# A change to a kernel

A Trainium2 kernel in raw Bass. Each change is traced through the code before it is run; then its result is given, and at the end why.

## The inputs

From the reference program:

~~~python
kernel_name = 'mk_prb_d2_jaxref_r4_60d1b3'
~~~

The reference program's inputs, by name, type and shape:

~~~text
L0_attn_x: float32 [2, 2048, 256]
L0_attn_W_z: float32 [256, 256]
L0_attn_W_params: float32 [96, 256]
L0_attn_conv_w: float32 [256, 1, 4]
L0_attn_W_dt: float32 [256, 64]
L0_attn_b_dt: float32 [256]
L0_attn_A_log: float32 [256, 16]
L0_attn_D: float32 [256]
L0_attn_W_out: float32 [256, 256]
L0_ffn_controller: float32 [256, 16, 4]
L0_ffn_f1: float32 [256, 16, 4, 64]
L0_ffn_f2: float32 [16, 4, 64, 256]
L0_ffn_bias: float32 [16, 4, 64]
L1_attn_fw_Win: float32 [256, 1024]
L1_attn_fw_convw: float32 [512, 4]
L1_attn_fw_convb: float32 [512]
L1_attn_fw_Wx: float32 [512, 48]
L1_attn_fw_Wdt: float32 [16, 512]
L1_attn_fw_bdt: float32 [512]
L1_attn_fw_Alog: float32 [512, 16]
L1_attn_fw_D: float32 [512]
L1_attn_fw_Wout: float32 [512, 256]
L1_attn_bw_Win: float32 [256, 1024]
L1_attn_bw_convw: float32 [512, 4]
L1_attn_bw_convb: float32 [512]
L1_attn_bw_Wx: float32 [512, 48]
L1_attn_bw_Wdt: float32 [16, 512]
L1_attn_bw_bdt: float32 [512]
L1_attn_bw_Alog: float32 [512, 16]
L1_attn_bw_D: float32 [512]
L1_attn_bw_Wout: float32 [512, 256]
L1_attn_fwn_w: float32 [256]
L1_attn_fwn_b: float32 [256]
L1_attn_fin_w: float32 [256]
L1_attn_fin_b: float32 [256]
L1_attn_ff_W1: float32 [256, 512]
L1_attn_ff_b1: float32 [512]
L1_attn_ff_W2: float32 [512, 256]
L1_attn_ff_b2: float32 [256]
L1_ffn_W_exp: float32 [256, 1024]
L1_ffn_b_exp: float32 [1024]
L1_ffn_up_weights: float32 [10, 512, 2, 2]
L1_ffn_up_bias: float32 [1024]
L1_ffn_down_weights: float32 [10, 512, 2, 2]
L1_ffn_W_con: float32 [1024, 256]
L1_ffn_b_con: float32 [256]
L1_ffn_down_bias: float32 [256]
~~~

## The kernel

This version passes the check below. Parts that the changes do not touch are left out, as marked.

~~~python
from contextlib import ExitStack
import concourse.bass as bass
from concourse import mybir
ALU = mybir.AluOpType
ACT = mybir.ActivationFunctionType
F32 = mybir.dt.float32
BF16 = mybir.dt.bfloat16
AX = mybir.AxisListType
P = 128
E = 256
C = E // P
B = 2
L = 2048
T = B * L
TT = 512
TC = 1024
NS = 16
KC = 4
PAD = KC - 1
LP = L + 2 * PAD
# ... lines 21 to 23 left out
EPS = 1e-5
ds = bass.ds
class Mem:
# ... lines 27 to 30 left out
        return self.ctx.enter_context(self.nc.sbuf_tensor(f"{self.tag}_{name}", shape, dt))
    def ps(self, name, shape, dt=F32):
        return self.ctx.enter_context(self.nc.psum_tensor(f"{self.tag}_{name}", shape, dt))
    def sem(self, name):
        Mem.used.append(self.nc.alloc_semaphore(name=f"{self.tag}_{name}"))
        return Mem.used[-1]
def clear_semaphores(nc):
    nc.clear_and_free_semaphores(Mem.used)
    nc.all_engine_barrier()
    Mem.used = []
def constants(nc, k):
    with ExitStack() as ctx:
        m = Mem(nc, ctx, "const")
        zeroed, step = m.sem("zeroed"), m.sem("step")
        block = ctx.enter_context(nc.Block())
        @block.vector
        def _(dve):
            dve.memset(k.mean[:], 1.0 / E)
            dve.memset(k.xn[:, :, :, 0:PAD], 0.0)
            dve.memset(k.xn[:, :, :, PAD + L:LP], 0.0).then_inc(zeroed, 1)
        @block.gpsimd
        def _(pool):
            pool.memset(k.ident[:], 0.0).then_inc(step, 1)
            pool.wait_ge(step, 1)
            pool.affine_select(out=k.ident[:], in_=k.ident[:], compare_op=ALU.not_equal, fill=1.0,
                               base=0, pattern=[[-1, P]], channel_multiplier=1).then_inc(step, 1)
def selectors(pool, k, built):
    pool.memset(k.sel[:], 0.0).then_inc(built, 1)
    for part in range(3):
        pool.wait_ge(built, 1 + part)
        pool.affine_select(out=k.sel[:], in_=k.sel[:], compare_op=ALU.not_equal, fill=1.0, base=-32 * part,
                           pattern=[[-1, NS], [0, P]], channel_multiplier=1).then_inc(built, 1)
def layernorm(nc, k, src, load=None, save=None, before=None):
    with ExitStack() as ctx:
        m = Mem(nc, ctx, "ln" if load is not None else "ln1")
        stat, var = m.ps("mean", [P, 2, TT]), m.ps("var", [P, 2, TT])
        sq = m.sb("sq", [P, 2, C, TT])
        logv, r0, r2, ra, rstd = (m.sb(n, [P, 2, TT]) for n in ("logv", "r0", "r2", "ra", "rstd"))
        half_mean = m.sb("half_mean", [P, P])
        epst = m.sb("eps", [P, 1])
        PB = L // TT
# ... lines 72 to 129 stand in the diff
        def _(pe):
            if before is not None:
                pe.sem_inc(before.out_ready, 2)
# ... lines 133 to 183 stand in the diff
            dve.memset(half_mean[:], 0.5 / E).then_inc(set_up, 1)
            if before is not None:
# ... lines 186 to 212 stand in the diff
    def __init__(self, m):
        banks = m.ps("banks", [P, 8, TT])
        self.banks = banks
        self.decay = [banks[:, 2 * j:2 * j + 2, :] for j in range(2)]
        self.chat = banks[:, 4:6, :]
        self.y = banks[:, 6:8, :]
        self.drive = m.sb("drive", [P, 3, TC])
        self.h = m.sb("h", [P, 3, TC])
        self.prod = m.sb("prod", [P, 2, TC])
        self.decay_ready = m.sem("decay_ready")
        self.drive_ready = m.sem("drive_ready")
        self.scan_done = m.sem("scan_done")
        self.prod_ready = m.sem("prod_ready")
        self.chat_ready = m.sem("chat_ready")
        self.sum_done = m.sem("sum_done")
def flat(ap):
    return ap.rearrange("p a t -> p (a t)")
def dve_credits(dve, r):
    dve.sem_inc(r.scan_done, CREDIT)
def split_rows(dve, step, i, rows, parts, half, mid, rest):
    dve.tensor_copy(parts[0:32, :], rows).then_inc(step, 1)
    dve.wait_ge(step, i * 5 + 1)
    dve.tensor_tensor(rest, rows, parts[0:32, :], ALU.subtract).then_inc(step, 1)
    dve.wait_ge(step, i * 5 + 2)
    dve.tensor_copy(mid, rest).then_inc(step, 1)
    dve.wait_ge(step, i * 5 + 3)
    dve.tensor_copy(parts[32:64, :], mid)
    dve.tensor_tensor(rest, rest, mid, ALU.subtract).then_inc(step, 1)
    dve.wait_ge(step, i * 5 + 4)
    dve.tensor_copy(parts[64:96, :], rest).then_inc(step, 1)
def mixer0(nc, k, acc):
    R = 64
    G = GROUPS
    a = k.a
    H2 = L // TC
    BY_POOL = (2, 5, 8, 11, 14)
    def pooled(i):
        return i % NS in BY_POOL
    def by_pool(i):
        return i // NS * len(BY_POOL) + sum(n < i % NS for n in BY_POOL)
# ... lines 253 to 255 left out
    c0_rows = nc.dram_tensor("c0_rows", (B * NS, L), F32, kind="Internal").ap()
    blocks = [(c, hf) for c in range(C) for hf in range(H2)]
    with ExitStack() as ctx:
# ... lines 259 to 263 left out
        ea, neg_a, mask, keep = (m.sb(n, [P, C * NS]) for n in ("ea", "neg_a", "mask", "keep"))
# ... lines 265 to 267 left out
        turns = [m.sb(f"turn{j}", [P, C, L + 1]) for j in range(B)]
        du = m.sb("du", [P, C, L])
        dd = m.sb("dd", [P, C, L])
        shared = m.sb("shared", [P, L])
        rows, dtin = shared[0:32, :], shared[64:64 + R, :]
        c_row, diag = m.sb("c_row", [P, TC]), m.sb("diag", [P, 2, P])
        parts = m.sb("parts", [96, L], BF16)
        state = m.sb("state", [P, C * (NS + 1)])
        zs = m.sb("zs", [P, C, L])
# ... lines 277 to 286 left out
        mid, rest = dd[0:32, 0, 0:L // 2].bitcast(BF16), dd[0:32, 1, :]
        (loaded, cleared, ea_ready, setup, rs_turned, rs_kept, tap0, tap_done, u_ready, par_ready, par_kept, split,
         dt_ready, abs_done, exp_done, one_more, log_done, soft_step, soft_done, u_first, du_ready, shaped, step_ready,
         rs_ready, mask_ready, saved, z_ready, gate_ready, y_step, gated, out_ready, added, sel_built,
         pooled_ready, row_loaded, rows_stored, rows_kept, diag_ready) = (m.sem(n) for n in (
             "loaded cleared ea_ready setup rs_turned rs_kept tap0 tap_done u_ready par_ready par_kept split "
             "dt_ready abs_done exp_done one_more log_done soft_step soft_done u_first du_ready shaped step_ready "
             "rs_ready mask_ready saved z_ready gate_ready y_step gated out_ready added sel_built "
# ... lines 295 to 306 left out
        def _(sp):
            sp.wait_ge(cleared, 1)
            for dst, src in (
# ... lines 310 to 318 left out
            ):
                sp.dma_start(dst, src).then_inc(loaded, 16)
            sp.sem_inc(rows_kept, 1)
            for b in range(B):
                sp.wait_ge(par_kept, b * 2 + 2)
                sp.dma_start(c0_rows[ds(b * NS, NS), :], rows[0:NS, :]).then_inc(rows_stored, 16)
                sp.wait_ge(rows_stored, b * 16 + 16)
                sp.sem_inc(rows_kept, 1)
                for i in range(UNITS):
                    if pooled(i):
                        hf = blocks[i // NS][1]
                        sp.wait_ge(pooled_ready, b * ALL_POOL + (1 + by_pool(i)))
                        sp.dma_start(c_row[:], c0_rows[ds(b * NS + i % NS, 1), hf * TC:(hf + 1) * TC].broadcast_to((P, TC))
                                     ).then_inc(row_loaded, 16)
        @block.gpsimd
        def _(pool):
            selectors(pool, k, sel_built)
            pool.sem_inc(pooled_ready, 1)
            for b in range(B):
                u = u_of(b)
                for c in range(C):
                    pool.wait_ge(u_first, b * C + (c + 1))
                    pool.tensor_tensor(du[:, c, :], u[:, c, 1:L + 1], u[:, c, 0:L], ALU.subtract).then_inc(du_ready, 1)
# ... lines 342 to 345 left out
                def products(i):
                    pool.wait_ge(r.scan_done, CREDIT + b * UNITS + (i + 1))
                    pool.wait_ge(row_loaded, b * (16 * ALL_POOL) + 16 * (by_pool(i) + 1))
                    pool.wait_ge(r.sum_done, CREDIT + b * UNITS + (i - 1))
                    pool.tensor_tensor(r.prod[:, i % 2, :], r.h[:, i % 3, :], c_row[:], ALU.mult).then_inc(pooled_ready, 1)
                drives(0)
                for i in range(UNITS):
                    if i + 1 < UNITS:
                        drives(i + 1)
                    if i and pooled(i - 1):
                        products(i - 1)
        @block.scalar
        def _(act):
            act.preload_act_table_set("natural_log_exp_and_others")
            act.wait_ge(loaded, LOADS)
            act.activation(ea[:], alog[:].rearrange("p c n -> p (c n)"), ACT.Exp).then_inc(ea_ready, 1)
# ... lines 362 to 364 left out
            for b in range(B):
                u, dt = u_of(b), dt_of(b)
                act.wait_ge(r.scan_done, CREDIT + b * UNITS)
                for c in range(C):
                    act.activation(u[:, c, 1:L + 1], k.xn[:, c, b, 0:L], ACT.Copy, scale=taps[:, c, 0:1]).then_inc(tap0, 1)
                act.wait_ge(par_ready, b + 1)
                act.wait_ge(rows_kept, b + 1)
                act.activation(dtin, flatb[64:128, 0:L], ACT.Copy).then_inc(par_kept, 1)
                act.activation(rows, flatb[0:32, 0:L], ACT.Copy).then_inc(par_kept, 1)
                for c in range(C):
                    act.wait_ge(tap_done, b * 6 + 3 * (c + 1))
                    act.activation(u[:, c, 1:L + 1], u[:, c, 1:L + 1], ACT.Silu).then_inc(u_ready, 1)
# ... lines 377 to 379 left out
                for g in range(G):
# ... lines 381 to 386 left out
                    act.activation(lin[s], x, ACT.Identity, bias=bdt[:, c:c + 1])
                    act.activation(ex[s], x, ACT.Abs, bias=bdt[:, c:c + 1]).then_inc(abs_done, 1)
                    act.wait_ge(abs_done, n + 1)
                    act.activation(ex[s], ex[s], ACT.Exp, scale=-1.0).then_inc(exp_done, 1)
                    act.wait_ge(exp_done, n + 1)
                    act.activation(part(dt, g, 1), ex[s], ACT.Identity, bias=one[:, 0:1]).then_inc(one_more, 1)
                    act.activation(lg[s], ex[s], ACT.Ln, bias=one[:, 0:1]).then_inc(log_done, 1)
# ... lines 394 to 401 left out
                def masked(i):
                    c = blocks[i // NS][0]
                    at = c * NS + i % NS
                    act.activation(r.drive[:, i % 3, :], part(dd, i // NS), ACT.Copy,
                                   scale=mask[:, at:at + 1]).then_inc(mask_ready, 1)
                def decays(i):
                    c = blocks[i // NS][0]
                    at = c * NS + i % NS
                    act.activation(decay[i % 2], part(dt, i // NS), ACT.Exp, scale=neg_a[:, at:at + 1]).then_inc(r.decay_ready, 1)
                def save_state(i):
# ... lines 412 to 416 left out
                    act.activation(state[:, at:at + 1], r.h[:, i % 3, TC - 1:TC], ACT.Copy).then_inc(saved, 1)
                def diagonal(i):
                    at = blocks[i // NS][0] * NS + i % NS
                    act.wait_ge(r.sum_done, CREDIT + b * UNITS + (i - 2))
                    act.activation(diag[:, by_pool(i) % 2, :], k.ident[:], ACT.Copy,
                                   scale=reff[:, at:at + 1]).then_inc(diag_ready, 1)
# ... lines 423 to 439 left out
        def _(dve):
            dve.memset(wpar[:], 0.0).then_inc(cleared, 1)
            dve.memset(one[:], 1.0)
            dve.sem_inc(added, 3)
            dve_credits(dve, r)
            dve.wait_ge(loaded, LOADS)
            dve.wait_ge(ea_ready, 1)
            dve.tensor_scalar(neg_a[:], ea[:], -1.0, None, ALU.mult).then_inc(setup, 1)
            dve.tensor_scalar(mask[:], ea[:], 1e-5, None, ALU.is_lt).then_inc(setup, 1)
            dve.wait_ge(setup, 2)
            dve.tensor_scalar(keep[:], mask[:], -1.0, 1.0, ALU.mult, ALU.add).then_inc(setup, 1)
# ... lines 451 to 456 left out
            dve.tensor_tensor(rsum[:], rec[:], keep[:], ALU.mult).then_inc(setup, 1)
# ... lines 458 to 461 left out
            def add_out(b, n):
                hf, c = n // C, n % C
                dve.wait_ge(out_ready, 1 + b * G + (n + 1))
                ac = acc[:, c, b * L + hf * TC:b * L + (hf + 1) * TC]
                dve.tensor_tensor(ac, flat(banks[:, 2 * n:2 * n + 2, :]), ac, ALU.add).then_inc(added, 1)
            for b in range(B):
                u, dt = u_of(b), dt_of(b)
                for c in range(C):
                    uc = u[:, c, 1:L + 1]
                    for t in range(1, KC):
# ... lines 472 to 475 left out
                        dve.scalar_tensor_tensor(out=uc, in0=k.xn[:, c, b, t:t + L], scalar=taps[:, c, t:t + 1],
                                                 in1=uc, op0=ALU.mult, op1=ALU.add).then_inc(tap_done, 1)
# ... lines 478 to 485 left out
                if b:
                    dve.wait_ge(saved, b * C * NS)
                for c in range(C):
                    dve.wait_ge(u_first, b * C + (c + 1))
                    dve.tensor_scalar(state[:, 1 + c * (NS + 1):(c + 1) * (NS + 1)], keep[:, c * NS:(c + 1) * NS],
                                      u[:, c, 0:1], None, ALU.mult)
# ... lines 492 to 504 left out
                def shape(c):
# ... lines 506 to 509 left out
                    dve.tensor_tensor(dd[:, c, :], u[:, c, 0:L], dt[:, c, 0:L], ALU.mult).then_inc(shaped, 1)
# ... lines 511 to 513 left out
                    for hf in range(H2):
# ... lines 515 to 517 left out
                        ins = dve.scalar_tensor_tensor(out=part(u, g, 1), in0=rs, scalar=dcol[:, c:c + 1],
                                                       in1=part(u, g, 1), op0=ALU.subtract, op1=ALU.mult)
                    ins.then_inc(step_ready, 1)
# ... lines 521 to 525 left out
                def scans(i):
# ... lines 527 to 530 left out
                    if i >= 3:
# ... lines 532 to 535 left out
                        if not blocks[(i - 3) // NS][1]:
                            dve.wait_ge(saved, b * (C * NS) + (blocks[(i - 3) // NS][0] * NS + (i - 3) % NS + 1))
                    if hf:
                        dve.wait_ge(saved, b * (C * NS) + (c * NS + i % NS + 1))
                    dve.tensor_tensor_scan(r.h[:, i % 3, :], decay[i % 2], r.drive[:, i % 3, :], state[:, at:at + 1],
                                           ALU.mult, ALU.add).then_inc(r.scan_done, 1)
                def products(i):
                    at = blocks[i // NS][0] * NS + i % NS
                    dve.wait_ge(r.scan_done, CREDIT + b * UNITS + (i + 1))
                    dve.wait_ge(r.chat_ready, b * ALL_DVE + by_dve(i + 1))
                    dve.wait_ge(r.sum_done, CREDIT + b * UNITS + i - 1 if i else CREDIT + b * UNITS)
                    dve.scalar_tensor_tensor(out=r.prod[:, i % 2, :], in0=r.h[:, i % 3, :], scalar=reff[:, at:at + 1],
                                             in1=flat(r.chat), op0=ALU.mult, op1=ALU.mult).then_inc(r.prod_ready, 1)
                def gate_y(g):
# ... lines 550 to 554 left out
                    dve.tensor_tensor(yg, yg, part(zs, g), ALU.mult).then_inc(gated, 1)
                scans(0)
                for i in range(UNITS):
                    if i + 1 < UNITS:
                        scans(i + 1)
                    if not pooled(i):
                        products(i)
# ... lines 562 to 564 left out
            for n in range(G):
                add_out(B - 1, n)
        @block.tensor
        def _(pe):
            pe.sem_inc(r.sum_done, CREDIT)
            pe.sem_inc(out_ready, 1)
            pe.wait_ge(loaded, LOADS)
# ... lines 572 to 576 left out
            for b in range(B):
                u, dt = u_of(b), dt_of(b)
                if b:
                    pe.wait_ge(added, 3 + b * G - 2)
                for q in range(4):
                    for c in range(C):
                        mm = pe.matmul(banks[:, q, :], wpar[:, c, :], k.xn[:, c, b, PAD + q * TT:PAD + (q + 1) * TT],
                                       start=c == 0, stop=c == C - 1)
                mm.then_inc(par_ready, 1)
                if b:
                    pe.wait_ge(added, 3 + b * G)
# ... lines 588 to 603 left out
                def gate_rows(g):
# ... lines 605 to 609 left out
                    for q in range(2):
                        for kk in range(C):
                            mm = pe.matmul(banks[:, z_bank[g] + q, :], wz[:, kk, c * P:(c + 1) * P],
                                           k.xn[:, kk, b, hf * TC + q * TT + PAD:hf * TC + (q + 1) * TT + PAD],
# ... lines 614 to 639 left out
                def add(i):
                    which = diag[:, by_pool(i) % 2, :] if pooled(i) else k.ident[:]
                    for q in range(2):
                        mm = pe.matmul(y_bank[:, q, :], which, r.prod[:, i % 2, q * TT:(q + 1) * TT],
                                       start=i % NS == 0, stop=True, skip_group_check=True)
                    mm.then_inc(r.sum_done, 1)
# ... lines 646 to 669 left out
def experts0(nc, k, acc):
    GS, SL, F = 16, 64, 64
    NG = L // GS
    QG = TT // GS
    NQ = L // TT
# ... lines 675 to 678 left out
    z = nc.dram_tensor("slot_outputs", (B, NG, SL, E), F32, kind="Internal").ap()
    with ExitStack() as keep:
        perm_t = Mem(nc, keep, "exp").sb("perm_t", [P, T])
        with ExitStack() as ctx:
            m = Mem(nc, ctx, "exa")
            ctrl, bias = m.sb("ctrl", [P, C, P]), m.sb("bias", [P, SL // 2])
# ... lines 685 to 697 left out
            (loaded, built, lg_ready, pstep, perm_ready, perm_kept, turned, xtok_ready, pq_ready, sel_ready, act_sel, dve_sel,
             in_ready, biased, inner_ready, fill_ready, act_kept, dve_kept) = (m.sem(n) for n in (
                 "loaded built lg_ready pstep perm_ready perm_kept turned xtok_ready pq_ready sel_ready act_sel dve_sel "
                 "in_ready biased inner_ready fill_ready act_kept dve_kept").split())
            f1_loaded, f2_loaded = ([m.sem(f"{n}{j}") for j in range(2)] for n in ("f1_loaded", "f2_loaded"))
            stored = [m.sem(f"stored{r}") for r in range(KEPT)]
            block = ctx.enter_context(nc.Block())
            @block.sync
            def _(sp):
                ctl = a["controller"].rearrange("(c p) m -> p c m", p=P)
                for dst, src in ((ctrl[:, :, 0:SL], ctl), (ctrl[:, :, SL:P], ctl), (bias[:], a["bias"]),
                                 (tie[:], a["tie"])):
                    sp.dma_start(dst, src).then_inc(loaded, 16)
                first = a["f1"].rearrange("(c p) (e s) f -> p c e s f", p=P, s=EG)
                second = a["f2"].rearrange("(e q two) f d -> (two f) e q d", e=NE, two=2)
                for n in range(B * NE):
# ... lines 714 to 721 left out
            def _(pool):
                for n in range(B * NE):
# ... lines 724 to 729 left out
                for r in range(KEPT):
                    pool.wait_ge(stored[r], 16 * (2 * B * NE // KEPT))
# ... lines 732 to 736 left out
            def _(act):
# ... lines 738 to 747 left out
                def keep_selected(i, hh):
# ... lines 749 to 751 left out
                    for v in (0, 1):
                        for c in range(C):
                            to, of = selected(i, hh, v, c)
                            ins = act.activation(to, of, ACT.Copy)
                    ins.then_inc(act_sel, 1)
# ... lines 757 to 764 left out
                for b in range(B):
# ... lines 766 to 773 left out
            def _(dve):
# ... lines 775 to 778 left out
                dve.wait_ge(loaded, 16 * 4)
                dve.wait_ge(built, 1)
                def choose(i):
# ... lines 782 to 796 left out
                    dve.tensor_tensor(pq[:].rearrange("p (g t) -> p g t", t=GS), ltg, parity[:],
                                      ALU.mult).then_inc(perm_ready, 1)
# ... lines 799 to 803 left out
                def keep_selected(i, hh):
# ... lines 805 to 807 left out
                    for v in (2, 3):
                        for c in range(C):
                            to, of = selected(i, hh, v, c)
                            ins = dve.tensor_copy(to, of)
                    ins.then_inc(dve_sel, 1)
                def relu(n):
# ... lines 814 to 818 left out
                    dve.tensor_tensor(inner[:, j], hidden[j].rearrange("p (s g) -> p s g", g=P),
                                      bias[:, at:at + EG // 2].unsqueeze(2).broadcast_to([P, EG // 2, P]),
# ... lines 821 to 831 left out
                for b in range(B):
# ... lines 833 to 845 left out
            def _(pe):
                def logits(i):
# ... lines 848 to 852 left out
                    for c in range(C):
                        mm = pe.matmul(banks[:, 0, :], ctrl[:, c, :], k.xn[:, c, b, PAD + q * TT:PAD + (q + 1) * TT],
                                       start=c == 0, stop=c == C - 1)
                    mm.then_inc(lg_ready, 1)
                def turn(i):
# ... lines 858 to 863 left out
                    for t in range(4):
                        for c in range(C):
                            o = (t * C + c) * P
                            at = PAD + q * TT + t * P
                            pe.transpose(banks[:, 1 + o // TT, o % TT:o % TT + P], k.xn[:, c, b, at:at + P], k.ident[:])
# ... lines 869 to 916 left out
                pe.wait_ge(loaded, 16 * 4)
                for b in range(B):
                    logits(b * NQ)
                    turn(b * NQ)
                    for i in range(b * NQ, (b + 1) * NQ):
                        ahead = i + 1 < (b + 1) * NQ
                        if ahead:
# ... lines 924 to 926 left out
                        if ahead:
# ... lines 928 to 935 left out
        layernorm(nc, k, acc, save=k.x1, before=Combine(acc, perm_t, z, k.ident[:]))
class Combine:
    def __init__(self, acc, perm_t, z, ident):
        self.acc, self.perm_t, self.z, self.ident = acc, perm_t, z, ident
    def place(self, m):
# ... lines 941 to 944 left out
        self.z_loaded = [m.sem(f"z_loaded{j}") for j in range(2)]
        (self.tok_ready, self.tok_kept, self.out_ready, self.added) = (m.sem(n) for n in (
            "tok_ready tok_kept out_ready added").split())
    def load(self, sp, i, i2, j):
        zr = self.z.rearrange("b (q r h) s d -> (h s) (b q) r d", h=2, r=TT // 32)
        sp.wait_ge(self.tok_ready, 8 + i * 4 - 4)
        sp.dma_start(self.zp[:, j], zr[:, ds(i, 1)].rearrange("p q r d -> p (q r) d")).then_inc(self.z_loaded[j], 16)
    def products(self, pe, i, i2, j):
        pe.wait_ge(self.z_loaded[j], i2 * 16 + 16)
        def turned(q):
            pe.wait_ge(self.tok_kept, 2 + i * 4 + (q + 1))
            if q == 0:
                pe.wait_ge(self.added, i + 2)
            for c in range(C):
                mm = pe.transpose(self.out[:, c, q * P:(q + 1) * P], self.tok[:, j, q, c * P:(c + 1) * P], self.ident)
            return mm
        for q in range(4):
            pe.wait_ge(self.tok_kept, 2 + i * 4 + (q - 1))
            for t in range(4):
                mm = pe.matmul(self.by_token[t * 32:(t + 1) * 32, q % 2, 0:E], self.perm_t[:, ds(i * TT + (q * 4 + t) * 32, 32)],
                               self.zp[:, j, q * 4 + t, :], start=True, stop=True)
            mm.then_inc(self.tok_ready, 1)
            if q:
                turned(q - 1)
        turned(3).then_inc(self.out_ready, 1)
    def keep(self, act, i, j):
        for q in range(4):
            act.wait_ge(self.tok_ready, 8 + i * 4 + (q + 1))
            act.wait_ge(self.out_ready, 2 + i - 1)
            act.activation(self.tok[:, j, q, :], self.by_token[:, q % 2, 0:E], ACT.Copy).then_inc(self.tok_kept, 1)
    def add(self, dve, i, j):
        dve.wait_ge(self.out_ready, 2 + (i + 1))
        ac = self.acc[:, :, ds(i * TT, TT)]
        dve.tensor_tensor(ac, self.out[:], ac, ALU.add).then_inc(self.added, 1)
# ... lines 979 to 1005 left out
def mixer1(nc, k):
# ... lines 1007 to 1009 left out
    NP = 2 * WAY
    NU = NP * UNITS
    SLOTS, HR = 4, 3
# ... lines 1013 to 1038 left out
    with ExitStack() as ctx:
# ... lines 1040 to 1045 left out
        centre = m.sb("centre", [P, 2, P])
# ... lines 1047 to 1060 left out
        res, sq = m.sb("res", [P, 2, C, TT]), m.sb("sq", [P, C, TT])
        yf = lin.rearrange("p (c t) -> p c t", c=C)
        logv, r0 = (m.sb(n, [P, TT]) for n in ("logv", "r0"))
# ... lines 1064 to 1067 left out
        (loaded, cleared, ea_ready, setup, averaged, in_loaded, wdt_loaded, wz_loaded, wout_loaded, wout_ready,
# ... lines 1069 to 1071 left out
         exp_done, one_more, log_done, soft_step, soft_done, dtu_ready) = (m.sem(n) for n in (
# ... lines 1073 to 1077 left out
        full, free = ([m.sem(f"{n}{j}") for j in range(2)] for n in ("full", "free"))
        row_loaded = [m.sem(f"row_loaded{j}") for j in range(SLOTS)]
        stored, yf_loaded = [m.sem(f"stored{j}") for j in range(2)], m.sem("yf_loaded")
# ... lines 1081 to 1084 left out
        def xs(p, c, hf):
# ... lines 1086 to 1091 left out
        def _(sp):
            def w_in(way, part):
                src = a[("fw", "bw")[way] + "_Win"].rearrange("(c p) m -> p c m", p=P)
                return win[:, :, part * D2:(part + 1) * D2], src[:, :, part * D2:(part + 1) * D2]
            def w_x(way):
                src = a[("fw", "bw")[way] + "_Wx"].rearrange("(c p) m -> p c m", p=P)
# ... lines 1098 to 1103 left out
            sp.dma_start(norm[:], a["fwn"]).then_inc(loaded, 16)
            for dst, src in (w_in(0, 0), *w_x(0), (wdt[64:64 + R, :], a["fw_Wdt"]), w_in(0, 1), w_out(0)):
                sp.dma_start(dst, src).then_inc(loaded, 16)
            for i, name in enumerate(("fw", "bw")):
                for dst, src in ((taps[:, i], a[name + "_convw"].rearrange("(c p) k -> p c k", p=P)),
# ... lines 1109 to 1112 left out
                    sp.dma_start(dst, src).then_inc(loaded, 16)
# ... lines 1114 to 1130 left out
            def side(p, s):
# ... lines 1132 to 1144 left out
                if p == WAY - 1 and s == 4:
                    sp.wait_ge(full[steps.bank("xi", p, MB - 1, 1)], steps.full("xi", p, MB - 1, 1))
                    sp.wait_ge(full[steps.bank("par", p, 1)], steps.full("par", p, 1))
                    for dst, src in (w_in(1, 0), *w_x(1)):
                        sp.dma_start(dst, src).then_inc(in_loaded, 16)
# ... lines 1150 to 1152 left out
                if p == WAY - 1 and s == 62:
                    sp.wait_ge(full[steps.bank("z", p, 3, 1)], steps.full("z", p, 3, 1))
                    dst, src = w_in(1, 1)
                    sp.dma_start(dst, src).then_inc(wz_loaded, 16)
                if p == WAY and s == 30:
                    sp.wait_ge(full[steps.bank("out", p - 1, 1, 1)], steps.full("out", p - 1, 1, 1))
                    dst, src = w_out(1)
                    sp.dma_start(dst, src).then_inc(wout_loaded, 16)
# ... lines 1161 to 1184 left out
        def _(pool):
            def times_u(p, g, hf):
                pool.wait_ge(soft_done, p * MB + g + 1)
                pool.wait_ge(u_ready, p * MB + g + 1)
                ins = pool.tensor_tensor(half(dtu[:, g, :], hf), half(dt[:, g, :], hf), half(u[:, p % 2, g, :], hf), ALU.mult)
# ... lines 1190 to 1199 left out
            def drives(un, hf):
# ... lines 1201 to 1206 left out
                ins = pool.tensor_tensor(half(side_in[:, 2, :], hf), half(spread[:, i % SLOTS, :], hf),
# ... lines 1208 to 1227 left out
        def _(act):
# ... lines 1229 to 1235 left out
            def decays(un):
# ... lines 1237 to 1241 left out
                act.activation(drive[un % 2] if pooled(un) else side_in[:, un % 2, :], dt[:, at // NS, :], ACT.Exp,
                               scale=neg_a[:, way(p), at:at + 1]).then_inc(decay_ready, 1)
# ... lines 1244 to 1260 left out
            def first_tap(p, g):
# ... lines 1262 to 1267 left out
                act.activation(u[:, p % 2, g, :], x[:, j, x0:x0 + TC], ACT.Identity, bias=small[:, way(p), 0, g:g + 1],
                               scale=taps[:, way(p), g, 0:1]).then_inc(tap0, 1)
# ... lines 1270 to 1305 left out
            def soft_in(p, g):
# ... lines 1307 to 1311 left out
                bias = small[:, way(p), 1, g:g + 1]
# ... lines 1313 to 1341 left out
            def roots(p, hf):
                i, key = 2 * p + hf, ("var", p, hf)
                act.wait_ge(full[steps.bank(*key)], steps.full(*key))
                if i > 2 * WAY:
                    act.wait_ge(scaled, C * (i - 2 * WAY))
                elif i:
                    act.wait_ge(y_out, i)
                act.activation(logv[:], side_bank(*key), ACT.Ln, bias=eps[:]).then_inc(logged, 1)
                act.wait_ge(logged, i + 1)
                act.activation(r0[:], logv[:], ACT.Exp, scale=-0.5).then_inc(root, 1)
                act.wait_ge(root, i + 1)
                act.activation(logv[:], r0[:], ACT.Square).then_inc(root_ready, 1)
            def side(p, s):
                own, ahead, behind = 0 <= p < NP, p + 1 < NP, p >= 1
# ... lines 1356 to 1418 left out
        def _(dve):
            def centre_wout(count):
# ... lines 1421 to 1424 left out
                for g in range(MB):
                    ins = dve.tensor_scalar(wout[:, g, :], wout[:, g, :], wsum[:, g:g + 1], None, ALU.add)
# ... lines 1427 to 1476 left out
            def normed(p, hf, c):
# ... lines 1478 to 1480 left out
                ins = dve.scalar_tensor_tensor(out=res[:, hf, c, :], in0=res[:, hf, c, :], scalar=norm_s[:, 0, c:c + 1],
# ... lines 1482 to 1486 left out
            def joined(p, hf, c):
# ... lines 1488 to 1492 left out
                ins = dve.scalar_tensor_tensor(out=res[:, hf, c, :], in0=res[:, hf, c, :], scalar=norm_s[:, 1, c:c + 1],
# ... lines 1494 to 1496 left out
            def side(p, s):
                own, ahead, behind = 0 <= p < NP, p + 1 < NP, p >= 1
# ... lines 1499 to 1574 left out
        def _(pe):
# ... lines 1576 to 1623 left out
            def var(p, hf):
# ... lines 1625 to 1640 left out
            def add(un):
                n = un % NS
                if n == 0:
                    pe.wait_ge(skip_done, un // NS + 1)
                pe.wait_ge(prod_ready, un + 1)
                for hf in range(2):
                    mm = pe.matmul(y_bank[:, hf, :], k.ident[:], half(prod[:, un % 2, :], hf), start=False, stop=True,
                                   skip_group_check=True)
                mm.then_inc(sum_done, 1)
            def side(p, s):
                own, ahead, behind = 0 <= p < NP, p + 1 < NP, p >= 1
# ... lines 1652 to 1693 left out
HB = H // P
LANE = 7
ACROSS = 3
def last(nc, k, out):
    FF = 512
    FB = FF // P
# ... lines 1700 to 1703 left out
    with ExitStack() as ctx:
# ... lines 1705 to 1712 left out
        f, g, sq = m.sb("f", [P, FB, TT]), m.sb("g", [P, HB, TT]), m.sb("sq", [P, C, TT])
        base = m.sb("base", [P, NT, C, TT])
        logv, r0, ra, rstd = (m.sb(n, [P, TT]) for n in ("logv", "r0", "ra", "rstd"))
# ... lines 1716 to 1765 left out
        def _(act):
            def across(w):
                for n in range(ACROSS):
                    src, dst = buffers(w, n)
                    if n:
                        act.wait_ge(crossed[w], n * HB)
                    for j in range(HB):
                        act.activation(dst[:, j, :], src[:, j, :], ACT.Copy,
                                       scale=fac[:, way[w][3], way[w][2] + n, j:j + 1]).then_inc(scaled[w], 1)
# ... lines 1775 to 1790 left out
            def root(i):
# ... lines 1792 to 1827 left out
        def _(dve):
            def across(w):
                for n in range(ACROSS):
                    src, dst = buffers(w, n)
# ... lines 1832 to 1853 left out
            def residual(i):
                dve.wait_ge(ff_ready, i + 1)
                dve.wait_ge(y_loaded[i % 2], 16 * (i // 2 + 1))
                for c in range(C):
                    ins = dve.scalar_tensor_tensor(out=base[:, i, c, :], in0=banks[:, 4 + c, :], scalar=vec[:, 0, c:c + 1],
                                                   in1=y[:, i % 2, c, :], op0=ALU.add, op1=ALU.add)
                ins.then_inc(summed, 1)
            def centre(i):
                dve.wait_ge(mean_ready, i + 1)
                dve.wait_ge(summed, i + 1)
                for c in range(C):
                    ins = dve.tensor_tensor(base[:, i, c, :], base[:, i, c, :], banks[:, 6, :], ALU.subtract)
                ins.then_inc(centred, 1)
            def finish(i):
# ... lines 1868 to 1882 left out
                for c in range(C):
                    dve.wait_ge(newton, 5 * i + 4 + c)
                    ins = dve.scalar_tensor_tensor(out=base[:, i, c, :], in0=base[:, i, c, :], scalar=add_b[:, c:c + 1],
# ... lines 1886 to 1889 left out
            for n in range(LANE):
                s = 1 << n
                for side in range(2):
                    ins = dve.tensor_copy(swap[:, n, :].rearrange("p (a two s) -> p a two s", two=2, s=s)[:, :, side, :],
# ... lines 1894 to 1927 left out
            for i in range(NT):
                dve.wait_ge(down_ready, i + 1)
                dve.wait_ge(finished, i + 1)
                for c in range(C):
                    ins = dve.tensor_tensor(base[:, i, c, :], banks[:, 4 + 2 * (i % 2) + c, :], base[:, i, c, :], ALU.add)
                ins.then_inc(o_ready, 1)
        @block.tensor
        def _(pe):
# ... lines 1936 to 1955 left out
            def mean(i):
# ... lines 1957 to 1969 left out
            def lanes(first, end):
                for s in range(first, end):
                    n, j = lane_steps[s]
                    for w in range(2):
# ... lines 1974 to 1979 left out
                        src = spare if w and n == 0 else way[w][0]
# ... lines 1981 to 2044 left out
        k.mean = m.sb("mean", [P, P])
        k.sel = m.sb("sel", [96, NS, P], BF16)
        k.xn = m.sb("xn", [P, C, B, LP])
# ... lines 2048 to 2112 left out
~~~

## The check

Each version is built for the chip and then run in the instruction-level simulator with its race detector on. The run must end, and the outputs must be finite and agree with the reference within bounds. A version can fail by a data race, a semaphore race, a deadlock, NaN or inf, wrong values, a read of memory that it has not written, or a refusal by the build. The simulator fills memory that was never written with NaN and refuses most reads of bytes that still belong to an earlier tile. The race detector takes semaphore waits and drains, with what follows from them, as order. Queue order serves between TensorE's matmuls and transposes, except in the row-tile case below; on another engine it does not order a compute instruction's write after an earlier compute instruction's read, whatever the distance. It also counts as data races, when nothing orders them, two engines on one PSUM bank and 32-partition quadrant, reads included; two matmuls from different row tiles of one tiling mode into one bank and quadrant; and two Pool instructions in which different Q7 cores both read or both write the same 16 partitions, the cores being counted from each operand's start partition. A wait on an engine's compute instruction covers its earlier compute instructions. Most reads of SBUF or PSUM bytes last written under another tensor's name are refused, padding included.

## Change 1, to the kernel above

~~~diff
--- before.py
+++ after.py
@@ -72,58 +72,45 @@
         set_up, mean_ready, centred = m.sem("set_up"), m.sem("mean_ready"), m.sem("centred")
         squared, var_ready, root, root_ready = m.sem("squared"), m.sem("var_ready"), m.sem("root"), m.sem("root_ready")
         logged, newton, normed, saved = m.sem("logged"), m.sem("newton"), m.sem("normed"), m.sem("saved")
-        loaded = [m.sem(f"loaded{q}") for q in range(PB)] if load is not None else None
+        loaded = [m.sem(f"loaded{i}") for i in range(B * PB)] if load is not None else None
         if before is not None:
             before.place(m)
         block = ctx.enter_context(nc.Block())
-        def over_batches(engine, body):
-            if before is None:
-                with engine.Fori(0, B) as b:
-                    body(b)
-            else:
-                for b in range(B):
-                    body(b)
-        def staggered(first_half, second_half, ahead=None):
+        tiles = [(b, q) for b in range(B) for q in range(PB)]
+        def staggered(first_half, second_half, ahead=None, lag=1):
             if ahead is not None:
-                ahead(0)
-            for q in range(PB):
-                if ahead is not None and q + 1 < PB:
-                    ahead(q + 1)
-                first_half(q)
-                if q:
-                    second_half(q - 1)
-            second_half(PB - 1)
+                ahead(*tiles[0])
+            for i in range(len(tiles) + lag):
+                if ahead is not None and i + 1 < len(tiles):
+                    ahead(*tiles[i + 1])
+                if i < len(tiles):
+                    first_half(*tiles[i])
+                if i >= lag:
+                    second_half(*tiles[i - lag])
         @block.sync
         def _(sp):
             if load is not None:
-                def body(b):
-                    for q in range(PB):
-                        sp.wait_ge(centred, b * (q + 2) + 1)
-                        sp.dma_start(src[:, :, ds(b * L + q * TT, TT)],
-                                     load.rearrange("(c p) t -> p c t", p=P)[:, :, ds(b * L + q * TT, TT)]
-                                     ).then_inc(loaded[q], 16)
-                over_batches(sp, body)
+                for b, q in tiles:
+                    sp.dma_start(src[:, :, b * L + q * TT:b * L + (q + 1) * TT],
+                                 load.rearrange("(c p) t -> p c t", p=P)[:, :, b * L + q * TT:b * L + (q + 1) * TT]
+                                 ).then_inc(loaded[b * PB + q], 16)
             if before is not None:
-                def body(b):
-                    for q in range(PB):
-                        before.load(sp, b * PB + q, b * (PB // 2) + q // 2, q % 2)
-                over_batches(sp, body)
+                for b, q in tiles:
+                    before.load(sp, b * PB + q, b * (PB // 2) + q // 2, q % 2)
         @block.gpsimd
         def _(pool):
             pool.sem_inc(normed, 2)
-            def body(b):
-                for q in range(PB):
-                    i = b * PB + q
-                    if save is not None:
-                        pool.wait_ge(before.added, 2 + (i + 1))
-                        pool.dma_start(save.rearrange("(c p) t -> p c t", p=P)[:, :, ds(b * L + q * TT, TT)],
-                                       src[:, :, ds(b * L + q * TT, TT)]).then_inc(saved, 16)
-                    pool.wait_ge(newton, 4 + 2 * i + 2)
-                    for c in range(C):
-                        xs = k.xn[:, c, b, ds(PAD + q * TT, TT)]
-                        ins = pool.tensor_tensor(xs, xs, rstd[:, q % 2, :], ALU.mult)
-                    ins.then_inc(normed, 1)
-            over_batches(pool, body)
+            for b, q in tiles:
+                i = b * PB + q
+                if save is not None:
+                    pool.wait_ge(before.added, 2 + (i + 1))
+                    pool.dma_start(save.rearrange("(c p) t -> p c t", p=P)[:, :, ds(b * L + q * TT, TT)],
+                                   src[:, :, ds(b * L + q * TT, TT)]).then_inc(saved, 16)
+                pool.wait_ge(newton, 4 + 2 * i + 2)
+                for c in range(C):
+                    xs = k.xn[:, c, b, ds(PAD + q * TT, TT)]
+                    ins = pool.tensor_tensor(xs, xs, rstd[:, q % 2, :], ALU.mult)
+                ins.then_inc(normed, 1)
             if save is not None:
                 pool.wait_ge(saved, 16 * B * PB)
         @block.tensor
@@ -133,51 +120,47 @@
                 pe.sem_inc(before.tok_ready, 8)
             pe.sem_inc(var_ready, 2)
             pe.wait_ge(set_up, 1)
-            def body(b):
-                def means(q):
-                    i = b * PB + q
-                    if load is not None:
-                        pe.wait_ge(loaded[q], b * 16 + 16)
-                    if before is not None:
-                        pe.wait_ge(before.added, 2 + (i + 1))
-                    pe.wait_ge(centred, i + 1)
-                    for c in range(C):
-                        mm = pe.matmul(stat[:, q % 2, :], half_mean[:], src[:, c, ds(b * L + q * TT, TT)],
-                                       start=c == 0, stop=c == C - 1)
-                    mm.then_inc(mean_ready, 1)
-                def variances(q):
-                    i = b * PB + q
-                    pe.wait_ge(squared, i + 1)
-                    pe.wait_ge(newton, 4 + 2 * i - 2)
-                    for c in range(C):
-                        mm = pe.matmul(var[:, q % 2, :], k.mean[:], sq[:, q % 2, c, :], start=c == 0, stop=c == C - 1)
-                    mm.then_inc(var_ready, 1)
-                staggered(means, variances, before and (lambda q: before.products(pe, b * PB + q, b * (PB // 2) + q // 2, q % 2)))
-            over_batches(pe, body)
+            def means(b, q):
+                i = b * PB + q
+                if load is not None:
+                    pe.wait_ge(loaded[i], 16)
+                if before is not None:
+                    pe.wait_ge(before.added, 2 + (i + 1))
+                pe.wait_ge(centred, i + 1)
+                for c in range(C):
+                    mm = pe.matmul(stat[:, q % 2, :], half_mean[:], src[:, c, ds(b * L + q * TT, TT)],
+                                   start=c == 0, stop=c == C - 1)
+                mm.then_inc(mean_ready, 1)
+            def variances(b, q):
+                i = b * PB + q
+                pe.wait_ge(squared, i + 1)
+                pe.wait_ge(newton, 4 + 2 * i - 2)
+                for c in range(C):
+                    mm = pe.matmul(var[:, q % 2, :], k.mean[:], sq[:, q % 2, c, :], start=c == 0, stop=c == C - 1)
+                mm.then_inc(var_ready, 1)
+            staggered(means, variances, before and (lambda b, q: before.products(pe, b * PB + q, b * (PB // 2) + q // 2, q % 2)))
         @block.scalar
         def _(act):
             act.preload_act_table_set("natural_log_exp_and_others")
             act.wait_ge(set_up, 1)
             if before is not None:
                 act.sem_inc(before.tok_kept, 2)
-            def body(b):
-                def squares(q):
-                    i = b * PB + q
-                    act.wait_ge(centred, 2 + (i + 1))
-                    act.wait_ge(var_ready, 1 + i)
-                    act.activation(sq[:, q % 2], k.xn[:, :, b, ds(PAD + q * TT, TT)], ACT.Square,
-                                   scale=2.0).then_inc(squared, 1)
-                def roots(q):
-                    i = b * PB + q
-                    act.wait_ge(var_ready, 2 + (i + 1))
-                    act.wait_ge(newton, 4 + 2 * i - 2)
-                    act.activation(logv[:, q % 2, :], var[:, q % 2, :], ACT.Ln, bias=epst[:, 0:1]).then_inc(logged, 1)
-                    act.wait_ge(logged, i + 1)
-                    act.activation(r0[:, q % 2, :], logv[:, q % 2, :], ACT.Exp, scale=-0.5).then_inc(root, 1)
-                    act.wait_ge(root, i + 1)
-                    act.activation(r2[:, q % 2, :], r0[:, q % 2, :], ACT.Square).then_inc(root_ready, 1)
-                staggered(squares, roots, before and (lambda q: before.keep(act, b * PB + q, q % 2)))
-            over_batches(act, body)
+            def squares(b, q):
+                i = b * PB + q
+                act.wait_ge(centred, 2 + (i + 1))
+                act.wait_ge(var_ready, 1 + i)
+                act.activation(sq[:, q % 2], k.xn[:, :, b, ds(PAD + q * TT, TT)], ACT.Square,
+                               scale=2.0).then_inc(squared, 1)
+            def roots(b, q):
+                i = b * PB + q
+                act.wait_ge(var_ready, 2 + (i + 1))
+                act.wait_ge(newton, 4 + 2 * i - 2)
+                act.activation(logv[:, q % 2, :], var[:, q % 2, :], ACT.Ln, bias=epst[:, 0:1]).then_inc(logged, 1)
+                act.wait_ge(logged, i + 1)
+                act.activation(r0[:, q % 2, :], logv[:, q % 2, :], ACT.Exp, scale=-0.5).then_inc(root, 1)
+                act.wait_ge(root, i + 1)
+                act.activation(r2[:, q % 2, :], r0[:, q % 2, :], ACT.Square).then_inc(root_ready, 1)
+            staggered(squares, roots, before and (lambda b, q: before.keep(act, b * PB + q, q % 2)))
         @block.vector
         def _(dve):
             dve.memset(epst[:], EPS)
@@ -186,27 +169,25 @@
                 dve.sem_inc(before.added, 2)
             dve.sem_inc(centred, 2)
             dve.sem_inc(newton, 4)
-            def body(b):
-                def centre(q):
-                    i = b * PB + q
-                    dve.wait_ge(mean_ready, i + 1)
-                    for c in range(C):
-                        ins = dve.scalar_tensor_tensor(
-                            out=k.xn[:, c, b, ds(PAD + q * TT, TT)], in0=src[:, c, ds(b * L + q * TT, TT)], scalar=-0.5,
-                            in1=stat[:, q % 2, :], op0=ALU.mult, op1=ALU.add)
-                    ins.then_inc(centred, 1)
-                def correct(q):
-                    i = b * PB + q
-                    j = q % 2
-                    dve.wait_ge(root_ready, i + 1)
-                    dve.scalar_tensor_tensor(out=ra[:, j, :], in0=var[:, j, :], scalar=EPS, in1=r2[:, j, :], op0=ALU.add,
-                                             op1=ALU.mult).then_inc(newton, 1)
-                    dve.wait_ge(newton, 4 + 2 * i + 1)
-                    dve.wait_ge(normed, 1 + i)
-                    dve.scalar_tensor_tensor(out=rstd[:, j, :], in0=ra[:, j, :], scalar=-3.0, in1=r0[:, j, :],
-                                             op0=ALU.add, op1=ALU.mult).then_inc(newton, 1)
-                staggered(centre, correct, before and (lambda q: before.add(dve, b * PB + q, q % 2)))
-            over_batches(dve, body)
+            def centre(b, q):
+                i = b * PB + q
+                dve.wait_ge(mean_ready, i + 1)
+                for c in range(C):
+                    ins = dve.scalar_tensor_tensor(
+                        out=k.xn[:, c, b, ds(PAD + q * TT, TT)], in0=src[:, c, ds(b * L + q * TT, TT)], scalar=-0.5,
+                        in1=stat[:, q % 2, :], op0=ALU.mult, op1=ALU.add)
+                ins.then_inc(centred, 1)
+            def correct(b, q):
+                i = b * PB + q
+                j = q % 2
+                dve.wait_ge(root_ready, i + 1)
+                dve.scalar_tensor_tensor(out=ra[:, j, :], in0=var[:, j, :], scalar=EPS, in1=r2[:, j, :], op0=ALU.add,
+                                         op1=ALU.mult).then_inc(newton, 1)
+                dve.wait_ge(newton, 4 + 2 * i + 1)
+                dve.wait_ge(normed, 1 + i)
+                dve.scalar_tensor_tensor(out=rstd[:, j, :], in0=ra[:, j, :], scalar=-3.0, in1=r0[:, j, :],
+                                         op0=ALU.add, op1=ALU.mult).then_inc(newton, 1)
+            staggered(centre, correct, before and (lambda b, q: before.add(dve, b * PB + q, q % 2)), lag=2)
 def scan_counts(it, g):
     return it * UNITS + g * NS
 class ScanRing:
~~~

### Trace

**Step 1, the hunks.**
- `loaded` grows from PB=4 to B*PB=8 semaphores, one per tile. `over_batches` (with its `Fori`) goes. `tiles` lists eight (b, q). `staggered` runs over all eight and takes `lag`.
- Sync: eight loads into `src` with no `centred` wait. `before.load` is flattened.
- Pool: same body, flattened.
- PE: `means` waits `loaded[i]` for 16; `variances` is unchanged. Lag 1.
- ACT: `squares`, `roots` flattened. Lag 1.
- DVE: `centre`, `correct` flattened. Lag 2.

Buffers in play: `stat`, `var` (two banks each), `sq`, `logv`, `r0`, `r2`, `ra`, `rstd` (two slots), `k.xn`, `src`, and Combine's `zp`, `tok`, `by_token`, `out`.

**Step 2, orders.** Index i = b*4+q, and PB is even, so q%2 = i%2 across the batch edge.
- PE turn i: products(i+1), means(i), variances(i-1).
- ACT turn i: keep(i+1), squares(i), roots(i-1).
- DVE turn i: add(i+1), centre(i), correct(i-2).

PE and ACT run `range(9)`; DVE runs `range(10)`: turn 7 gives centre(7), correct(5), turn 8 correct(6), turn 9 correct(7). Every half runs eight times.

**Step 3, does lag 2 on DVE deadlock?** `centred` starts at 2, `newton` at 4, `var_ready` at 2, `normed` at 2.
- Turn 0: means(0) needs centred 1, then centre(0).
- Turn 1: means(1) needs 2. variances(0) needs squared 1 and newton 2. squares(1) needs centred 4, so centre(1); roots(0) needs var_ready 3.
- Turn 2: means(2) needs centred 3, centre(0). variances(1) needs newton 4, met. DVE does centre(2), then correct(0), which needs root_ready 1 from ACT turn 1. newton becomes 6.
- Turn 3: variances(2) needs newton 4+4-2=6, given by correct(0), which stands before centre(3). roots(2) needs 6 also.

In general variances(k) and roots(k) need correct(k-2), at DVE turn k, while they stand in turn k+1. correct(k-2) needs roots(k-2), at ACT turn k-1. Before it DVE has centre(k), which needs means(k), behind variances(k-2), which needs correct(k-4) at DVE turn k-2. Every chain goes back in turns. A lag of 3 would put correct(k-2) in turn k+1, after centre(k+1); lag 2 keeps a turn in hand.

**Step 4, the end.** variances(7) and roots(7) need newton 16, corrects 0 to 5; correct(5) is in DVE turn 7. correct(6) needs root_ready 7, and correct(7) needs 8 plus normed 8, i.e. Pool tiles 0 to 5. Pool tile 5 needs newton 16. It ends.

**Step 5, does Combine stall when run ahead over the batch edge?** In DVE turn 3, add(4) needs out_ready 2+5, from products(4) in PE turn 3, behind variances(1), which needs newton 4. products(4) needs `z_loaded[0]` at i2*16+16 with i2=2, so 48: loads 0, 2, 4. load(4) waits tok_ready 8+16-4=20, products 0 to 2. `turned(0)` needs added 6, adds 0 to 3; add(3) is in DVE turn 2. keep(4) in ACT turn 3 follows roots(1), which needs newton 4. No cycle closes. The z loads on one semaphore stay distinct too: load(i+2) starts only after products(i), which waited for load(i) in full.

**Step 6, are the two-slot buffers still deep enough?**
- `stat`: means(i) waits centred i+1, so centre(i-2) is done with that bank. Centre(i-1) reads the other bank.
- `var`: variances(i) waits newton 2+2i, so correct(i-2), the last reader, is done. Roots(i-2) was before it. DVE's read of `var` comes after root_ready, so after ACT's read of that bank.
- `sq`: squares(i) waits var_ready 1+i, variances(i-2).
- `logv`, `r0`, `r2`: roots(i) waits for correct(i-2) in full, both newton increments; its own older Exp and Square are covered through root_ready.
- `ra`: correct(i) overwrites what correct(i-2)'s second op read on the same queue, which queue order does not cover. root_ready i+1 follows roots(i), which waited newton 2+2i, that op's completion.
- `rstd`: `normed` 1+i covers Pool tile i-2.

The depth is held by waits, not by the lag.

**Step 7, xn and src.** Centre(i) writes a tile of `k.xn`; squares(i) waits centred 3+i. Pool multiplies in place after newton 6+2i, a DVE increment behind centre(i) and behind roots(i), thus behind squares(i). The extra centre that now runs before correct touches another tile. add(i) writes `src`; means(i) waits added 3+i, and centre(i) follows through mean_ready. Pool's save waits 3+i, and nothing rewrites that tile.

**Step 8, the loads without `centred`.** The old wait for b=0 was 1, met by DVE's own `sem_inc`, so it guarded no data. For b=1 it was q+3, against a tile that nobody reads before. The eight destinations b*L+q*TT are disjoint. The Trainium skill's DMA page warns of two DMAs in flight sharing a semaphore; with eight now in flight, each has its own, and `pe.wait_ge(loaded[i], 16)` waits for the full count. All eight are waited for, and `centre` follows through mean_ready. The allocation of `acc` is in lines left out, so who held its bytes earlier cannot be read here; the first loads went out equally early before.

**Step 9, semaphores and build.** Does any wait admit a different increment? Each of `centred`, `newton`, `squared`, `root_ready`, `normed`, `mean_ready` has one incrementing engine in program order. Four more semaphores in the first layernorm are few beside the 256 on the core, of which some are reserved, though the total is in left-out lines. No buffer grows and operands are unchanged. `ds` and a plain `b` index already took Python ints in the `before` case; the second lambdas take (b, q), and `ahead(*tiles[0])` matches. No use of `over_batches` or one-argument callbacks remains in the hunks.

**Step 10, weighing.** No fault was found. The riskiest new access is PE's variances(i) into `var[:, i%2]` while DVE lags two tiles; `pe.wait_ge(newton, 4 + 2 * i - 2)` closes it, and the correct it needs sits a turn earlier. The unseen allocation and semaphore total leave a small doubt. The forecast is a pass.

Verdict before the run: it passes the check (chance of passing: 93 in 100).

### Result

The version passed the check. It also gave the right result on a Trainium2 chip.

## Why change 1 passed

A near version failed with a semaphore race:

~~~text
SemaphoreRace: PE (I-118) waits for semaphore $113 ln_loaded0 >= 16, which can be met by SP (I-78) (incremented it to 16) and also by SP (I-82) (incremented it to 32): on hardware the wait may pass after either.
~~~

From that version to this one:

~~~diff
--- before.py
+++ after.py
@@ -73,5 +73,5 @@
         squared, var_ready, root, root_ready = m.sem("squared"), m.sem("var_ready"), m.sem("root"), m.sem("root_ready")
         logged, newton, normed, saved = m.sem("logged"), m.sem("newton"), m.sem("normed"), m.sem("saved")
-        loaded = [m.sem(f"loaded{q}") for q in range(PB)] if load is not None else None
+        loaded = [m.sem(f"loaded{i}") for i in range(B * PB)] if load is not None else None
         if before is not None:
             before.place(m)
@@ -94,5 +94,5 @@
                     sp.dma_start(src[:, :, b * L + q * TT:b * L + (q + 1) * TT],
                                  load.rearrange("(c p) t -> p c t", p=P)[:, :, b * L + q * TT:b * L + (q + 1) * TT]
-                                 ).then_inc(loaded[q], 16)
+                                 ).then_inc(loaded[b * PB + q], 16)
             if before is not None:
                 for b, q in tiles:
@@ -124,5 +124,5 @@
                 i = b * PB + q
                 if load is not None:
-                    pe.wait_ge(loaded[q], b * 16 + 16)
+                    pe.wait_ge(loaded[i], 16)
                 if before is not None:
                     pe.wait_ge(before.added, 2 + (i + 1))
~~~

The most exposed place is the load path. The change drops `sp.wait_ge(centred, b * (q + 2) + 1)`. For the second batch that wait needed `centred` at q + 3. With 2 credited at the start, this meant centre(0) to centre(q) of the first batch were done, so `means(q)` had already passed its wait on `loaded[q]` before the second load on that semaphore was issued.

The near version has no such wait and still uses `.then_inc(loaded[q], 16)` twice per semaphore. The message shows it: `ln_loaded0` is brought to 16 by I-78 and to 32 by I-82, four loads later, and PE's I-118 waits for 16 with nothing ordering the second load's increments after that wait or after the first load's increments.

Here `loaded[b * PB + q]` gives each of the eight loads its own semaphore, and `pe.wait_ge(loaded[i], 16)` needs all of its only increment. The race rule comes from the message. The Trainium skill's DMA page adds why it matters on hardware: a DMA's 16 increments come from engines that finish independently, so two DMAs in flight on one semaphore can fill the count before the first has landed.

The DVE lag of 2 is safe because `variances` and `roots` wait `newton` at 2 + 2i, which correct(i-2) reaches in DVE turn i, one turn before those halves run.

The trace in hindsight. The forecast was right. Step 8 decided the load path: one semaphore per load, full count. It never said what the dropped wait did for the second batch, namely order the second increment of `loaded[q]` after PE's first wait.

False in step 8: "the first loads went out equally early before". Formerly they waited for `centred` at 1, met by DVE's `sem_inc(centred, 2)`; now nothing holds them.

The counts in steps 2 to 7 recount correctly, including `newton` 16 for tile 7, `z_loaded[0]` 48 and `tok_ready` 20. Step 10 ranked `var` as riskiest, while the near version broke at `loaded`. Steps 8 and 9 left the placement of `acc` and the semaphore total open, in omitted lines; the pass settles both for the check, and the chip run gave the right result.

To carry over. When a wait is removed from a DMA-issuing loop whose loads reuse a semaphore, check whether that wait also kept the next load's increments behind the consumer's earlier wait or behind the earlier load's increments; if it did and nothing else does, and the consumer waits for less than the total of the loads in flight, give each load that may be in flight its own semaphore or put such a wait back.
